# A change to a kernel

A Trainium2 kernel in raw Bass. Each change is traced through the code before it is run; then its result is given, and at the end why.

## The inputs

From the reference program:

~~~python
kernel_name = 'mk_seq_postln_d1_jaxref_r8_7db3f8'
_drawn_inputs = setup_inputs
def setup_inputs(seed: int=0):
    np.random.seed(seed)
    _w = jnp.asarray
    def _L0_attn_setup():
        import jax, jax.numpy as jnp
        import numpy as np
        N_HEADS = 16
        key = jax.random.key(seed)
        ks = jax.random.split(key, 8)
        B, T, D = (2, 256, 128)
        hd, rank = (D // N_HEADS, 32)
        std = 0.02
        inp = {'x': jax.random.normal(ks[0], (B, T, D), jnp.float32), 'Wq': jax.random.normal(ks[1], (D, D), jnp.float32) * std, 'bq': jnp.zeros((D,), jnp.float32), 'Wk': jax.random.normal(ks[2], (D, D), jnp.float32) * std, 'bk': jnp.zeros((D,), jnp.float32), 'Wv': jax.random.normal(ks[3], (D, D), jnp.float32) * std, 'bv': jnp.zeros((D,), jnp.float32), 'Wo': jax.random.normal(ks[4], (D, D), jnp.float32) * std, 'bo': jnp.zeros((D,), jnp.float32), 'U': jnp.linalg.qr(jax.random.normal(ks[5], (hd, rank), jnp.float32))[0], 'V': jnp.linalg.qr(jax.random.normal(ks[6], (hd, rank), jnp.float32))[0]}
        return inp
    _L0_attn_in = _L0_attn_setup()
    def _L0_ffn_setup():
        import jax, jax.numpy as jnp
        import numpy as np
        D_MODEL = 128
        NUM_EXPERTS = 8
        HIDDEN = 512
        TOP_K = 2
        key = jax.random.key(seed)
        ks = jax.random.split(key, 6)
        x = jax.random.normal(ks[0], (2, 128, D_MODEL), dtype=jnp.float32)
        gate_w = jax.random.normal(ks[1], (NUM_EXPERTS, D_MODEL), dtype=jnp.float32) * (1.0 / np.sqrt(D_MODEL))
        w1 = jax.random.normal(ks[2], (NUM_EXPERTS, HIDDEN, D_MODEL), dtype=jnp.float32) * (1.0 / np.sqrt(D_MODEL))
        b1 = jax.random.normal(ks[3], (NUM_EXPERTS, HIDDEN), dtype=jnp.float32) * 0.01
        w2 = jax.random.normal(ks[4], (NUM_EXPERTS, D_MODEL, HIDDEN), dtype=jnp.float32) * (1.0 / np.sqrt(HIDDEN))
        b2 = jax.random.normal(ks[5], (NUM_EXPERTS, D_MODEL), dtype=jnp.float32) * 0.01
        return {'x': x, 'gate_w': gate_w, 'w1': w1, 'b1': b1, 'w2': w2, 'b2': b2}
    _L0_ffn_in = _L0_ffn_setup()
    _d = {'L0_attn_x': _L0_attn_in['x'], 'L0_attn_Wq': _L0_attn_in['Wq'], 'L0_attn_bq': _L0_attn_in['bq'], 'L0_attn_Wk': _L0_attn_in['Wk'], 'L0_attn_bk': _L0_attn_in['bk'], 'L0_attn_Wv': _L0_attn_in['Wv'], 'L0_attn_bv': _L0_attn_in['bv'], 'L0_attn_Wo': _L0_attn_in['Wo'], 'L0_attn_bo': _L0_attn_in['bo'], 'L0_attn_U': _L0_attn_in['U'], 'L0_attn_V': _L0_attn_in['V'], 'L0_ffn_gate_w': _L0_ffn_in['gate_w'], 'L0_ffn_w1': _L0_ffn_in['w1'], 'L0_ffn_b1': _L0_ffn_in['b1'], 'L0_ffn_w2': _L0_ffn_in['w2'], 'L0_ffn_b2': _L0_ffn_in['b2']}
    _x0 = _d['L0_attn_x']
    _d['L0_attn_x'] = jax.random.normal(jax.random.fold_in(jax.random.key(seed), 1), (16, 512, 128), dtype=_x0.dtype)
    del _x0
    return _d
def setup_inputs(seed=0):
    import zlib
    import numpy as np
    out = dict(_drawn_inputs(seed))
    spreads = {'L0_attn_bq': (0.0, 0.8),
     'L0_attn_bk': (0.0, 0.8),
     'L0_attn_bv': (0.0, 0.1),
     'L0_attn_bo': (0.0, 0.1)}
    factors = {'L0_attn_Wq': 8.0,
     'L0_attn_Wk': 8.0,
     'L0_attn_Wv': 3.771,
     'L0_ffn_b1': 8.0,
     'L0_ffn_b2': 8.0}
    for name, (base, spread) in spreads.items():
        noise = np.random.default_rng([zlib.crc32(name.encode()), seed]).standard_normal(out[name].shape)
        drawn = base * np.exp(spread * noise) if base else spread * noise
        out[name] = jnp.asarray(drawn.astype(out[name].dtype))
    for name, factor in factors.items():
        out[name] = (out[name] * factor).astype(out[name].dtype)
    return out
~~~

## The kernel

This version passes the check below. Parts that the changes do not touch are left out, as marked.

~~~python
import concourse.bass as bass
from concourse import mybir
import struct
from contextlib import ExitStack
B, T, D = 16, 512, 128
H, R = 16, 8
E, HID = 8, 512
P = 128
QT = T // P
HB = HID // P
EPS = 1e-5
HG = 4
UNITS = H * QT
GROUP = UNITS // HG
SLOTS = 6
PROD_ROWS = SLOTS * R
MAX_ROW = 96
STACK = MAX_ROW + 3
P_RING = 16
AV_LAG = 7
CAP = B * T + P
TILES = 2 * B * T // P + E
ROW = D + 2
TOP_STEPS = 19
V_COLS = R + 1
Q_RUNS = ((0, 0, 3), (3, 0, 2), (5, 0, 1))
K_RUNS = ((0, 0, 3), (3, 1, 2), (5, 2, 1))
def av_schedule():
    at = {}
    for j in range(UNITS // 4):
        for half, off in enumerate((0, 2) if j % QT else (1, 3)):
            last, slot = divmod(4 * j + AV_LAG + off, UNITS)
            at.setdefault(slot, []).append((j, half, bool(last)))
    return at
AV_AT = av_schedule()
Y_OUT = AV_LAG + QT * 4 - GROUP
EXPERT_AT = [UNITS - 4 * (E - e) for e in range(E)]
TWO_ONES = struct.unpack("<f", struct.pack("<I", 0x3F803F80))[0]
class Batch:
    def __init__(self, i, c):
        self.i, self.c = i, c
        self.parity = c % 2
    def __add__(self, d):
        return Batch(self.i, self.c + d)
    def count(self, per_batch, events):
        return self.i * (2 * per_batch) + (self.c * per_batch + events)
    def count_parity(self, per_batch, events):
        return self.i * per_batch + ((self.c // 2) * per_batch + events)
    def row(self):
        return self.i * (2 * T) + self.c * T
def is_first(b):
    return isinstance(b.i, int) and b.c == -2
def wait(engine, sem, value):
    if isinstance(value, int) and value <= 0:
        return
    engine.wait_ge(sem, value)
def build_layer(nc, x, wq, bq, wk, bk, wv, bv, wo, bo, u, v, gate_w, w1, b1, w2, b2, out):
    fp32, bf16 = mybir.dt.float32, mybir.dt.bfloat16
    ALU, ACT, AX = mybir.AluOpType, mybir.ActivationFunctionType, mybir.AxisListType
    SCALE = float(v.shape[1]) ** -0.5
    x_rows = x.rearrange("b t d -> (b t) d")
    out_rows = out.rearrange("b t d -> (b t) d")
    q_parts_d = [nc.dram_tensor(f"q_parts_d{n}", (3 * R, H, T), bf16, kind="Internal").ap() for n in range(2)]
    k_parts_d = [nc.dram_tensor(f"k_parts_d{n}", (3 * R, H, T), bf16, kind="Internal").ap() for n in range(2)]
    x1_d = nc.dram_tensor("x1_d", (B * T, D), fp32, kind="Internal").ap()
    routed_d = nc.dram_tensor("routed_d", (E * CAP + P, ROW), fp32, kind="Internal").ap()
    y_d = nc.dram_tensor("y_d", (2 * B * T, D), fp32, kind="Internal").ap()
    i32 = mybir.dt.int32
    top = ExitStack()
    def sem(name):
        return top.enter_context(nc.semaphore(name))
    with top:
        def sb(name, shape, dt=fp32):
            return top.enter_context(nc.sbuf_tensor(name, shape, dt))
# ... lines 75 to 95 left out
        with att:
            def asb(name, shape, dt=fp32):
                return att.enter_context(nc.sbuf_tensor(name, shape, dt))
# ... lines 99 to 113 left out
            HALF = UNITS // 2
# ... lines 115 to 130 left out
            before = asb("before", [P, P], bf16)
# ... lines 132 to 177 left out
            st_ps = [att.enter_context(nc.psum_tensor(f"st_ps{n}", [P, T], fp32)) for n in range(2)]
            sm_ps = [att.enter_context(nc.psum_tensor(f"sm_ps{n}", [P, 2, T], fp32)) for n in range(2)]
            av_ps = att.enter_context(nc.psum_tensor("av_ps", [P, T], fp32))
            misc_ps = att.enter_context(nc.psum_tensor("misc_ps", [P, T], fp32))
# ... lines 182 to 184 left out
            experts_ps, experts_copied = sem("experts_ps"), sem("experts_copied")
            cleared, cleared_pool = sem("cleared"), sem("cleared_pool")
            x_loaded = [sem(f"x_loaded{n}") for n in range(2)]
            table_step = sem("table_step")
            gate_loaded, pads_ready, pads_stored = sem("gate_loaded"), sem("pads_ready"), sem("pads_stored")
            pe_setup, dve_setup, place_ready = sem("pe_setup"), sem("dve_setup"), sem("place_ready")
            def clear_q(engine, n):
                return engine.memset(q_stack[n][0:MAX_ROW, :, :].rearrange("p h t -> p (h t)").bitcast(fp32), 0.0)
            def clear_k(engine, n):
                return engine.memset(k_stack[n][0:MAX_ROW, :, :].rearrange("p h t -> p (h t)").bitcast(fp32), 0.0)
            def ones_k(engine, n):
                return engine.memset(k_stack[n][MAX_ROW:STACK, :, :].rearrange("p h t -> p (h t)").bitcast(fp32), TWO_ONES)
            with nc.Block() as block:
                @block.sync
                def _(sp):
                    for n, w in enumerate((wq, wk, wv, wo)):
                        sp.dma_start(w_nat[:, n, :], w).then_inc(w_loaded, 16)
                    for n, w in enumerate((v, u)):
                        sp.dma_start(vu[:, n, :], w).then_inc(vu_loaded, 16)
                    for n, w in enumerate((bq, bk, bv)):
                        sp.dma_start(bcols[:, n:n + 1], w.rearrange("(p a) -> p a", a=1)).then_inc(b_loaded, 16)
                    sp.dma_start(bo_b[:, :], bo.rearrange("(a n) -> a n", a=1).to_broadcast([P, D])).then_inc(bo_loaded, 16)
                    sp.dma_start(gate_n[:, :], gate_w).then_inc(gate_loaded, 16)
                    sp.dma_start(b1_n[:, :], b1.rearrange("e (h p) -> (e h) p", p=P)).then_inc(b1_loaded, 16)
                    for n in range(2):
                        sp.dma_start(x_in[n][:, :, :], x_rows[n * T:(n + 1) * T, :].rearrange("(t p) d -> p t d", p=P)).then_inc(x_loaded[n], 16)
                    sp.wait_ge(bo_loaded, 16)
                    sp.wait_ge(pads_ready, 2)
                    sp.dma_start(routed_d[E * CAP:E * CAP + P, :], pad_rows[:, :]).then_inc(pads_stored, 16)
                    sp.wait_ge(pads_stored, 16)
# ... lines 215 to 275 left out
                def _(dve):
                    dve.wait_ge(pe_setup, 1)
                    nc.vector.tensor_copy(vu_rep[:, :, :].rearrange("p a r -> p (a r)"), misc_ps[:, 0:2 * R]).then_inc(dve_setup, 1)
                    dve.wait_ge(dve_setup, 1)
                    dve.wait_ge(const_ready, 3)
                    mask_h = head_mask[:, :].unsqueeze(1).to_broadcast([P, R, H])
                    mask_r = head_mask[:, :].unsqueeze(2).to_broadcast([P, H, R])
                    nc.vector.tensor_tensor(v_rh[:, :, :], vu_rep[:, 0, :].unsqueeze(2).to_broadcast([P, R, H]), mask_h, ALU.mult).then_inc(dve_setup, 1)
                    nc.vector.tensor_tensor(v_hr[:, :, :], vu_rep[:, 0, :].unsqueeze(1).to_broadcast([P, H, R]), mask_r, ALU.mult).then_inc(dve_setup, 1)
                    nc.vector.tensor_tensor(u_hr[:, :, :], vu_rep[:, 1, :].unsqueeze(1).to_broadcast([P, H, R]), mask_r, ALU.mult).then_inc(dve_setup, 1)
                    dve.wait_ge(b_loaded, 48)
                    nc.vector.tensor_copy(bv_wide[:, :], bcols[:, 2:3].to_broadcast([P, P])).then_inc(dve_setup, 1)
                    dve.wait_ge(pe_setup, 2)
                    nc.vector.tensor_copy(wo_nt[:, :], st_ps[0][:, 0:P]).then_inc(dve_setup, 1)
                    nc.vector.tensor_copy(gate_t[:, :], st_ps[1][:, 0:E]).then_inc(dve_setup, 1)
                    nc.vector.tensor_copy(experts[:, :, B1], st_ps[1][:, E:E + E * HB].rearrange("p (e h) -> p e h", h=HB)).then_inc(dve_setup, 1)
                    dve.wait_ge(place_ready, 2)
                    nc.vector.tensor_copy(tile_no[:, :], tile_no_i[:, :]).then_inc(dve_setup, 1)
                    nc.vector.memset(one_row[:, :], 1.0).then_inc(dve_setup, 1)
                    nc.vector.tensor_copy(place_f[:, :, :], place_i[:, :, :]).then_inc(dve_setup, 1)
                    nc.vector.memset(av_ps[:, :], 0.0).then_inc(dve_setup, 1)
                @block.scalar
                def _(act):
                    act.wait_ge(pe_setup, 3)
                    for n, w in enumerate((wq_t, wk_t, wv_t)):
                        nc.scalar.activation(w[:, :], sm_ps[0][:, 0, n * P:(n + 1) * P], ACT.Copy)
                    act.wait_ge(pe_setup, 4)
                    nc.scalar.activation(bq_c[:, :], sm_ps[1][:, 0, 0:1], ACT.Copy, scale=SCALE)
                    nc.scalar.activation(bk_c[:, :], sm_ps[1][:, 0, 1:2], ACT.Copy)
                    nc.scalar.activation(bv_b[:, :], sm_ps[1][:, 0, P:2 * P], ACT.Copy)
                    act.wait_ge(pe_setup, 5)
                    nc.scalar.activation(wo_t[:, :], sm_ps[1][:, 1, 0:P], ACT.Copy)
# ... lines 308 to 313 left out
            S = {n: sem(n) for n in names.split()}
# ... lines 315 to 319 left out
            LOADS = (len(K_RUNS) + len(Q_RUNS)) * 16
# ... lines 321 to 328 left out
            def split_q(engine, queue, n):
                queue.wait_ge(S["q_sb"], n.count(1, 1))
                wait(queue, S["parts_stored"], n.count(32, 0))
                wait(queue, S["split_done"], n.count(2, 0))
                split(engine, queue, q_f[:, :], q_parts, rest[:, :], zeros[:, :], S["qpart_ready"], lambda k: n.count(3, k), S["split_done"])
            def split_k(engine, queue, n):
                queue.wait_ge(S["k_sb"], n.count(1, 1))
                queue.wait_ge(S["split_done"], n.count(2, 1))
                split(engine, queue, k_f[:, :], k_parts, rest[:, :], zeros[:, :], S["kpart_ready"], lambda k: n.count(3, k), S["split_done"])
            def schedule(engine, body):
                def flags(n):
                    return 0 <= n < B, 0 <= n + 1 < B, n + 2 < B, 0 <= n - 1 < B, 0 <= n - 2 < B
                for n in range(-2, 3):
                    body(Batch(0, n), *flags(n))
                with engine.Fori(1, B // 2 - 2) as i:
                    for c in (1, 2):
                        body(Batch(i, c), *flags(2 + c))
                for n in range(B - 3, B + 2):
                    body(Batch(0, n), *flags(n))
            with nc.Block() as block:
# ... lines 349 to 495 left out
                        def y_out(n, hg):
                            act.wait_ge(S["av_done"], n.count(16, 4 * hg + 4))
                            wait(act, S["yt_done"], n.count(HG, hg - 1))
                            nc.scalar.activation(y_sb[hg % 2][:, :], av_ps[:, :], ACT.Copy).then_inc(S["y_ready"], 1)
# ... lines 500 to 536 left out
                            if cur:
                                act.wait_ge(S["st_done"], b.count(UNITS, s + 1))
                                if s % 4 == 0:
                                    wait(act, S["av_done"], b.count(16, s // 4 - P_RING // 4 + 1))
                                nc.scalar.activation(probs[:, s % P_RING, :], st_ps[s % 2][:, :], ACT.Exp).then_inc(S["exp_done"], 1)
                    schedule(act, body)
                @block.vector
                def _(dve):
                    def body(b, cur, nxt, proj, prev, prev2):
                        n1, n2, p1, p2 = b + 1, b + 2, b + -1, b + -2
                        def neg(n, half):
                            dve.wait_ge(S["maxt_done"], n.count(2, half + 1))
                            wait(dve, S["maxsplit_done"], n.count(2, half - 1))
                            nc.vector.tensor_scalar(neg_max[half][:, :], misc_ps[0:HALF, 0:P], -1.0, None, ALU.mult).then_inc(S["negmax_sb"], 1)
                        def y_normalise(n, hg):
                            dve.wait_ge(S["yt_done"], n.count(HG, hg + 1))
                            ps = misc_ps[:, :].rearrange("p (t g c) -> p t g c", t=QT, g=HG)
                            nc.vector.reciprocal(inv_sum[:, hg, :, :], ps[:, :, :, R]).then_inc(S["yn_inv"], 1)
                            dve.wait_ge(S["yn_inv"], n.count(HG, hg + 1))
                            wait(dve, S["ynt_done"], n.count(1, 0))
                            nc.vector.tensor_tensor(y_norm[:, :, HG * hg:HG * hg + HG, :], ps[:, :, :, 0:R],
                                                    inv_sum[:, hg, :, :].unsqueeze(3).to_broadcast([P, QT, HG, R]), ALU.mult).then_inc(S["yn_sb"], 1)
                        def layernorm(n):
                            dve.wait_ge(S["wo_done"], n.count(1, 1))
                            dve.wait_ge(S["xbo_ready"], n.count(1, 1))
                            nc.vector.tensor_tensor(res[:, :, :].rearrange("p t d -> p (t d)"), misc_ps[:, :],
                                                    x_bo[:, :, :].rearrange("p t d -> p (t d)"), ALU.add).then_inc(S["res_ready"], 1)
                            dve.wait_ge(S["res_ready"], n.count(1, 1))
                            for t in range(QT):
                                nc.vector.bn_stats(stats[:, t, :], res[:, t, :]).then_inc(S["stats_ready"], 1)
                        def moments(n):
                            for t in range(QT):
                                nc.vector.bn_aggr(mean_var[:, t, :], stats[:, t, :]).then_inc(S["mv_ready"], 1)
                        def scale_out(n):
                            dve.wait_ge(S["rstd_ready"], n.count(1, 1))
                            wait(dve, x1_stored[n.parity], n.count_parity(16, 0))
                            wait(dve, scattered[n.parity], n.count_parity(8 * 16, 0))
                            for t in range(QT):
                                nc.vector.tensor_scalar(rows[n.parity][0][:, t, 0:D], res[:, t, :], mean_var[:, t, 0:1], rstd[:, t:t + 1],
                                                        ALU.subtract, ALU.mult).then_inc(S["x1_ready"], 1)
                        def choose(n, k):
                            lg = misc_ps[:, 0:QT * E].rearrange("p (t e) -> p t e", e=E)
                            wide = lambda t: t[:, :].unsqueeze(2).to_broadcast([P, QT, E])
                            ch, rw = chosen[n.parity], rows[n.parity]
                            if k == 0:
                                dve.wait_ge(S["logits_done"], n.count(1, 1))
                            else:
                                dve.wait_ge(S["top_step"], n.count(TOP_STEPS, max(k - 1, 1)))
                            if k == 0:
                                step = nc.vector.tensor_reduce(top_logit[:, :], lg, AX.X, ALU.max)
                            elif k == 1:
                                step = nc.vector.tensor_tensor(logits[:, :, :], lg, wide(top_logit), ALU.subtract)
                                step.then_inc(S["logits_sb"], 1)
                                return
                            elif k == 2:
                                step = nc.vector.tensor_reduce(gate_sum[:, :], exps[:, :, :], AX.X, ALU.add)
                            elif k == 3:
                                step = nc.vector.reciprocal(gate_inv[:, :], gate_sum[:, :])
                            elif k == 4:
                                step = nc.vector.tensor_tensor(gate_p[:, :, :], exps[:, :, :], wide(gate_inv), ALU.mult)
                            elif k in (5, 11):
                                w = k // 11
                                step = nc.vector.tensor_reduce(best[w][:, :], (gate_p, others)[w][:, :, :], AX.X, ALU.max)
                            elif k in (6, 12):
                                w = k // 12
                                step = nc.vector.tensor_tensor(tied[:, :, :], (gate_p, others)[w][:, :, :], wide(best[w]), ALU.is_equal)
                            elif k in (7, 13):
                                step = nc.vector.tensor_tensor(tied_w[:, :, :], tied[:, :, :], prefer[:, :, :], ALU.mult)
                            elif k in (8, 14):
                                step = nc.vector.tensor_reduce(first[:, :], tied_w[:, :, :], AX.X, ALU.max)
                            elif k in (9, 15):
                                step = nc.vector.tensor_tensor(ch[k // 15][:, :, :], tied_w[:, :, :], wide(first), ALU.is_equal)
                            elif k == 10:
                                step = nc.vector.scalar_tensor_tensor(others[:, :, :], ch[0][:, :, :], -2.0, gate_p[:, :, :], ALU.mult, ALU.add)
                            elif k == 16:
                                step = nc.vector.tensor_tensor(pair_sum[:, :], best[0][:, :], best[1][:, :], ALU.add)
                            elif k == 17:
                                step = nc.vector.reciprocal(pair_inv[:, :], pair_sum[:, :])
                            elif k in (18, 19):
                                step = nc.vector.tensor_tensor(rw[k - 18][:, :, D], best[k - 18][:, :], pair_inv[:, :], ALU.mult)
                            elif k == 20:
                                step = nc.vector.tensor_tensor(chosen_any[n.parity][:, :, :], ch[0][:, :, :], ch[1][:, :, :], ALU.add)
                                step.then_inc(S["choice_done"], 1)
                                return
                            step.then_inc(S["top_step"], 1)
                        def route(n, k):
                            ch, rw = chosen[n.parity], rows[n.parity]
                            before_tile = misc_ps[:, 0:QT * E].rearrange("p (t e) -> p t e", e=E)
                            if k == 0:
                                dve.wait_ge(S["rank_done"], n.count(1, 1))
                            if k > 0:
                                dve.wait_ge(S["slot_step"], n.count(8, k))
                            if k == 7:
                                wait(dve, S["place_next"], n.count(1, 0))
                            if k == 0:
                                step = nc.vector.tensor_tensor(slot[:, :, :], before_tile, next_row[:, :].unsqueeze(1).to_broadcast([P, QT, E]), ALU.add)
                            elif k == 1:
                                step = nc.vector.tensor_tensor(next_row[:, :], misc_ps[:, QT * E:(QT + 1) * E], next_row[:, :], ALU.add)
                            elif k in (2, 4):
                                step = nc.vector.tensor_tensor(slot_of[:, :, :], slot[:, :, :], ch[k // 4][:, :, :], ALU.mult)
                            elif k in (3, 5):
                                step = nc.vector.tensor_reduce(slot_f[:, k // 5, :], slot_of[:, :, :], AX.X, ALU.add)
                            elif k == 6:
                                step = nc.vector.tensor_copy(slot_i[n.parity][:, :, :], slot_f[:, :, :])
                            elif k == 7:
                                for w in range(2):
                                    step = nc.vector.tensor_copy(rw[w][:, :, D + 1].bitcast(i32), place_f[:, w, :])
                                    if w == 0:
                                        step.then_inc(S["place_out"], 1)
                            elif k == 8:
                                step = nc.vector.tensor_scalar(place_f[:, :, :], place_f[:, :, :], float(T), None, ALU.add)
                                step.then_inc(S["place_next"], 1)
                                return
                            step.then_inc(S["slot_step"], 1)
                        for s in range(UNITS):
                            if s == 4 and cur:
                                neg(b, 1)
                            if 26 <= s <= 34 and prev2:
                                route(p2, s - 26)
                            if s == 52 and prev:
                                choose(p1, 0)
                                choose(p1, 1)
                            if s == 56 and prev:
                                dve.wait_ge(S["exps_sb"], p1.count(1, 1))
                            if s >= 56 and prev:
                                choose(p1, s - 54)
                            if s <= 10 and prev2:
                                choose(p2, s + 10)
                            if s == 17 and prev:
                                y_normalise(p1, 3)
                            if s == 23 and prev:
                                layernorm(p1)
                            if s == 30 and cur:
                                y_normalise(b, 0)
                            if s == 34 and nxt:
                                dve.wait_ge(S["v_done"], n1.count(1, 1))
                                wait(dve, S["av_done"], b.count(16, 0))
                                nc.vector.tensor_tensor(v_one[n1.parity][:, :, :, 0:R], misc_ps[:, :].rearrange("p (t h r) -> p t h r", t=QT, h=H),
                                                        bv_b[:, :].rearrange("p (h r) -> p h r", h=H).unsqueeze(1).to_broadcast([P, QT, H, R]),
                                                        ALU.add).then_inc(S["v_sb"], 1)
                            if s == 36 and prev:
                                scale_out(p1)
                            if s == 39 and nxt:
                                neg(n1, 0)
                            if s == 44 and cur:
                                y_normalise(b, 1)
                            if s == 59 and cur:
                                y_normalise(b, 2)
                            if s == 25 and prev:
                                dve.wait_ge(S["stats_ready"], p1.count(QT, QT))
                            if nxt and s % 2 == 1:
                                dve.wait_ge(S["sm_done"], n1.count(32, s // 2 + 1))
                                if s % HALF == 1:
                                    wait(dve, S["maxt_done"], b.count(2, s // HALF + 1))
                                nc.vector.tensor_reduce(row_max[:, s - 1:s + 1], sm_ps[(s // 2) % 2][:, :, :], AX.X, ALU.max).then_inc(S["red_done"], 1)
                            if s == 25 and prev:
                                moments(p1)
                    clear_k(nc.vector, 0).then_inc(cleared, 1)
                    split_q(nc.vector, dve, Batch(0, 0))
                    split_k(nc.vector, dve, Batch(0, 0))
                    for clear in (clear_q, clear_k, ones_k):
                        clear(nc.vector, 1).then_inc(cleared, 1)
                    schedule(dve, body)
                    def step(n, instruction):
                        instruction.then_inc(table_step, 1)
                        dve.wait_ge(table_step, n)
                    step(1, nc.vector.tensor_copy(next_row_i[:, :], next_row[0:1, :]))
                    step(2, nc.vector.tensor_tensor(count_e[:, :], next_row[0:1, :], row_base[:, :], ALU.subtract))
                    step(3, nc.vector.tensor_scalar(tiles_i[:, 0, :], count_e[:, :], float(P - 1), None, ALU.add))
                    step(4, nc.vector.tensor_scalar(tiles_i[:, 1, :], tiles_i[:, 0, :], P.bit_length() - 1, None, ALU.arith_shift_right))
                    step(5, nc.vector.tensor_copy(tiles_of[:, :], tiles_i[:, 1, :]))
                    step(6, nc.vector.tensor_tensor_scan(last_tile[:, :], one_row[:, :], tiles_of[:, :], 0.0, ALU.mult, ALU.add))
                    step(7, nc.vector.tensor_scalar(jump[:, :], tiles_of[:, :], float(-P), float(CAP), ALU.mult, ALU.add))
                    step(8, nc.vector.tensor_tensor(past[:, :, :], last_tile[:, :].unsqueeze(1).to_broadcast([1, TILES, E]),
                                                    tile_no[:, :].unsqueeze(2).to_broadcast([1, TILES, E]), ALU.is_le))
                    step(9, nc.vector.tensor_reduce(table_f[:, 0, :], past[:, :, :], AX.X, ALU.add))
                    step(10, nc.vector.tensor_scalar(tile_expert[:, :], table_f[:, 0, :], float(E - 1), None, ALU.min))
                    step(11, nc.vector.tensor_tensor(past_jump[:, :, :], past[:, :, :], jump[:, :].unsqueeze(1).to_broadcast([1, TILES, E]), ALU.mult))
                    step(12, nc.vector.tensor_reduce(table_f[:, 1, :], past_jump[:, :, :], AX.X, ALU.add))
                    step(13, nc.vector.scalar_tensor_tensor(table_f[:, 2, :], tile_no[:, :], float(P), table_f[:, 1, :], ALU.mult, ALU.add))
                    nc.vector.tensor_scalar(tile_row[:, :], table_f[:, 2, :], float(E * CAP), None, ALU.min).then_inc(table_step, 1)
                @block.gpsimd
                def _(pool):
                    def body(b, cur, nxt, proj, prev, prev2):
                        n1, n2, p1, p2 = b + 1, b + 2, b + -1, b + -2
                        def split_max(n, half):
                            pool.wait_ge(S["negmax_sb"], n.count(2, half + 1))
                            wait(pool, maxrow_loaded[half], n.count(48, 0))
                            wait(pool, S["maxsplit_done"], n.count(2, half))
                            split(nc.gpsimd, pool, neg_max[half][:, :], max_parts[half], max_rest[:, :], zeros[0:HALF, 0:P], S["maxpart_ready"],
                                  lambda k: n.count(6, 3 * half + k), S["maxsplit_done"])
                        if cur:
                            split_max(b, 1)
                        if prev:
                            pool.wait_ge(xres_loaded[p1.parity], p1.count_parity(16, 16))
                            wait(pool, S["res_ready"], p1.count(1, 0))
                            nc.gpsimd.tensor_tensor(x_bo[:, :, :], x_res[p1.parity][:, :, :], bo_b[:, :].unsqueeze(1).to_broadcast([P, QT, D]),
                                                    ALU.add).then_inc(S["xbo_ready"], 1)
                        if proj and not is_first(b):
                            split_q(nc.gpsimd, pool, n2)
                        if prev:
                            pool.wait_ge(S["mv_ready"], p1.count(QT, QT))
                            nc.gpsimd.tensor_tensor(var_eps[:, :], mean_var[:, :, 1], eps_t[:, :], ALU.add).then_inc(S["vareps_ready"], 1)
                            pool.wait_ge(S["vareps_ready"], p1.count(1, 1))
                            wait(pool, S["x1_ready"], p1.count(QT, 0))
                            nc.gpsimd.tensor_tensor(rstd[:, :], var_eps[:, :], neg_half[:, :], ALU.pow).then_inc(S["rstd_ready"], 1)
                        if proj and not is_first(b):
                            split_k(nc.gpsimd, pool, n2)
                        if prev2:
                            pool.wait_ge(S["place_out"], p2.count(1, 1))
                            pool.wait_ge(S["slot_step"], p2.count(8, 8))
                            pool.wait_ge(S["copied"], p2.count(1, 1))
                        if nxt:
                            split_max(n1, 0)
                        if prev2:
                            for w in range(2):
                                for t in range(QT):
                                    nc.gpsimd.indirect_dma_start(
                                        routed_d, bass.IndirectOffsetOnAxis(ap=slot_i[p2.parity][:, w, t:t + 1], axis=0),
                                        rows[p2.parity][w][:, t, :], None).then_inc(scattered[p2.parity], 16)
                    for clear in (clear_q, ones_k):
                        clear(nc.gpsimd, 0).then_inc(cleared_pool, 1)
                    schedule(pool, body)
                @block.sync
                def _(sp):
                    def body(b, cur, nxt, proj, prev, prev2):
                        n1, n2, p1, p2 = b + 1, b + 2, b + -1, b + -2
                        row_of = {n: sp.snap(n.row()) if not isinstance(n.i, int) else n.row() for n in (n2, b, p1)}
                        def tokens(dram, n):
                            return dram[bass.ds(row_of[n], T), :].rearrange("(t p) d -> p t d", p=P)
                        def max_rows(n, half):
                            sp.wait_ge(S["maxsplit_done"], n.count(2, half + 1))
                            for part in range(3):
                                sp.dma_start(q_stack[n.parity][MAX_ROW + part:MAX_ROW + part + 1, half * H // 2:(half + 1) * H // 2, :].rearrange("a h (t p) -> a (h t) p", p=P),
                                             max_parts[half][:, part, :]).then_inc(maxrow_loaded[half], 16)
                        def stacks(n, hg):
                            heads = slice(HG * hg, HG * hg + HG)
                            for slot, part, count in K_RUNS:
                                source = k_parts_d[n.parity][part * R:(part + 1) * R, heads, :].rearrange("(c r) h t -> c r h t", c=1)
                                sp.dma_start(k_stack[n.parity][slot * R:(slot + count) * R, heads, :],
                                             source.to_broadcast([count, R, HG, T])).then_inc(stack_loaded[hg], 16)
                            for slot, part, count in Q_RUNS:
                                sp.dma_start(q_stack[n.parity][slot * R:(slot + count) * R, heads, :],
                                             q_parts_d[n.parity][part * R:(part + count) * R, heads, :]).then_inc(stack_loaded[hg], 16)
                        if is_first(b):
                            sp.wait_ge(cleared, 1)
                            sp.wait_ge(cleared_pool, 2)
                        if is_first(p1):
                            sp.wait_ge(cleared, 4)
                        if proj and not is_first(b) and not is_first(p1):
                            wait(sp, S["xt_done"], b.count(1, 1))
                            sp.dma_start(x_in[n2.parity][:, :, :], tokens(x_rows, n2)).then_inc(x_loaded[n2.parity], 16)
                        if nxt:
                            wait(sp, S["sm_done"], b.count(32, 32))
                            stacks(n1, HG - 1)
                        if cur:
                            wait(sp, S["xbo_ready"], p1.count(1, 0))
                            sp.dma_start(x_res[b.parity][:, :, :], tokens(x_rows, b)).then_inc(xres_loaded[b.parity], 16)
                            max_rows(b, 1)
                        if proj:
                            for parts_d, parts, done in ((q_parts_d, q_parts, 1), (k_parts_d, k_parts, 2)):
                                sp.wait_ge(S["split_done"], n2.count(2, done))
                                sp.dma_start(parts_d[n2.parity].rearrange("(s r) h t -> s (r h) t", r=R).rearrange("s p t -> p s t"),
                                             parts[:, :, :]).then_inc(S["parts_stored"], 16)
                        if prev:
                            sp.wait_ge(S["x1_ready"], p1.count(QT, QT))
                            sp.dma_start(tokens(x1_d, p1), rows[p1.parity][0][:, :, 0:D]).then_inc(x1_stored[p1.parity], 16)
                        if nxt:
                            max_rows(n1, 0)
                        if proj:
                            sp.wait_ge(S["parts_stored"], n2.count(32, 32))
                            stacks(n2, 0)
                            stacks(n2, 1)
                            wait(sp, S["sm_done"], n1.count(32, 24))
                            stacks(n2, 2)
                        if is_first(b):
                            sp.dma_start(w1_n, w1.rearrange("e (h p) d -> p (e h) d", p=P)).then_inc(experts_loaded, 16)
                            sp.dma_start(w2_n, w2.rearrange("e d h -> d e h")).then_inc(experts_loaded, 16)
                            sp.dma_start(experts[:, :, B2], b2.rearrange("(a e) d -> a e d", a=1).to_broadcast([P, E, D])).then_inc(b2_loaded, 16)
                    schedule(sp, body)
                    sp.wait_ge(b2_loaded, 16)
                    sp.wait_ge(table_step, 1)
                    for e in range(E):
                        end = sp.value_load(next_row_i[0:1, e:e + 1], min_val=e * CAP, max_val=e * CAP + B * T)
                        sp.dma_start(routed_d[bass.ds(end, P), :], pad_rows[:, :]).then_inc(pads_stored, 16)
                    sp.wait_ge(pads_stored, 16 + 16 * E)
                    for n in range(2):
                        sp.wait_ge(x1_stored[n], 16 * (B // 2))
                        sp.wait_ge(scattered[n], B // 2 * 8 * 16)
        moe, fin = ExitStack(), ExitStack()
        x1_sb = fin.enter_context(nc.sbuf_tensor("x1_sb", [P, B, QT, D], fp32))
        x1_back = sem("x1_back")
        with moe:
            def msb(name, shape, dt=fp32):
                return moe.enter_context(nc.sbuf_tensor(name, shape, dt))
            RING = 8
            x_rows_sb = [msb(f"x_rows_sb{n}", [P, ROW]) for n in range(RING)]
            xt_sb = [msb(f"xt_sb{n}", [P, P]) for n in range(2)]
            w_cur = [msb(f"w_cur{n}", [P, B2.stop]) for n in range(4)]
            hidden = [msb(f"hidden{n}", [P, HB, P]) for n in range(4)]
            hidden_r = [msb(f"hidden_r{n}", [P, HB, P]) for n in range(4)]
            y_bias = [msb(f"y_bias{n}", [P, D]) for n in range(2)]
            y_out = [msb(f"y_out{n}", [P, D]) for n in range(RING)]
            up_ps = [moe.enter_context(nc.psum_tensor(f"up_ps{n}", [P, HID], fp32)) for n in range(4)]
            down_ps = [moe.enter_context(nc.psum_tensor(f"down_ps{n}", [P, D], fp32)) for n in range(2)]
            xt_ps = [moe.enter_context(nc.psum_tensor(f"xt_ps{n}", [P, P], fp32)) for n in range(2)]
            names = "xt_done xt_out w_copied up_done biased relu_out down_done y_bias_done y_done"
            M = {n: sem("moe_" + n) for n in names.split()}
            rows_loaded = [sem(f"rows_loaded{n}") for n in range(RING)]
            y_scattered = [sem(f"y_scattered{n}") for n in range(RING)]
            def loop_tiles(engine, step):
                for u in range(RING):
                    step(0, u)
                with engine.Fori(1, TILES // RING - 1) as i:
                    for u in range(RING):
                        step(i, u)
                for u in range(RING):
                    step(TILES // RING - 1, u)
            def before_last(i, u):
                return (i, u - 2) if u >= 2 else (i - 1, u + RING - 2)
            with nc.Block() as block:
                @block.sync
                def _(sp):
                    def load(i, u):
                        row = sp.value_load(tile_row[0:1, bass.ds(i * RING + u, 1)], min_val=0, max_val=E * CAP)
                        wait(sp, y_scattered[u], i * 16)
                        sp.dma_start(x_rows_sb[u][:, :], routed_d[bass.ds(row, P), :]).then_inc(rows_loaded[u], 16)
                        if isinstance(i, int) and i:
                            per_tile = B // RING
                            for b in range(u * per_tile, (u + 1) * per_tile):
                                sp.dma_start(x1_sb[:, b, :, :], x1_d[b * T:(b + 1) * T, :].rearrange("(t p) d -> p t d", p=P)).then_inc(x1_back, 16)
                    loop_tiles(sp, load)
                    for n in range(RING):
                        sp.wait_ge(y_scattered[n], 16 * (TILES // RING))
                @block.tensor
                def _(pe):
                    def x_transpose(i, u):
                        pe.wait_ge(rows_loaded[u], i * 16 + 16)
                        wait(pe, M["xt_out"], i * RING + (u - 1))
                        nc.tensor.transpose(xt_ps[u % 2][:, :], x_rows_sb[u][:, 0:D], ident[:, :]).then_inc(M["xt_done"], 1)
                    def up(i, u):
                        pe.wait_ge(M["xt_out"], i * RING + (u + 1))
                        pe.wait_ge(M["w_copied"], i * RING + (u + 1))
                        wait(pe, M["biased"], i * RING + (u - 3))
                        for h in range(HB):
                            last = nc.tensor.matmul(up_ps[u % 4][:, h * P:(h + 1) * P], w_cur[u % 4][:, h * P:(h + 1) * P], xt_sb[u % 2][:, :],
                                                    start=True, stop=True)
                        last.then_inc(M["up_done"], 1)
                    def down(i, u):
                        pe.wait_ge(M["relu_out"], i * RING + (u + 1))
                        wait(pe, M["y_bias_done"], i * RING + (u - 1))
                        for h in range(HB):
                            last = nc.tensor.matmul(down_ps[u % 2][:, :], hidden_r[u % 4][:, h, :],
                                                    w_cur[u % 4][:, HID + h * D:HID + (h + 1) * D],
                                                    start=(h == 0), stop=(h == HB - 1))
                        last.then_inc(M["down_done"], 1)
                    def step(i, u):
                        pi, pu = before_last(i, u)
                        ni, nu = (i, u + 1) if u < RING - 1 else (i + 1, 0)
                        has_last = not (isinstance(i, int) and i == 0 and u < 2)
                        has_next = not (isinstance(i, int) and i == TILES // RING - 1 and u == RING - 1)
                        if has_next:
                            x_transpose(ni, nu)
                        up(i, u)
                        if has_last:
                            down(pi, pu)
                    x_transpose(0, 0)
                    loop_tiles(pe, step)
                    for u in (RING - 2, RING - 1):
                        down(TILES // RING - 1, u)
                @block.scalar
                def _(act):
                    def copy_w(i, u):
                        e = act.value_load(tile_expert[0:1, bass.ds(i * RING + u, 1)], min_val=0, max_val=E - 1)
                        wait(act, M["y_bias_done"], i * RING + (u - 3))
                        nc.scalar.activation(w_cur[u % 4][:, :], experts[:, bass.ds(e, 1), :].rearrange("p a h -> p (a h)"),
                                             ACT.Copy).then_inc(M["w_copied"], 1)
                    def step(i, u):
                        if not (isinstance(i, int) and i == TILES // RING - 1 and u == RING - 1):
                            copy_w(*((i, u + 1) if u < RING - 1 else (i + 1, 0)))
                        act.wait_ge(M["biased"], i * RING + (u + 1))
                        wait(act, M["down_done"], i * RING + (u - 3))
                        nc.scalar.activation(hidden_r[u % 4][:, :, :], hidden[u % 4][:, :, :], ACT.Relu).then_inc(M["relu_out"], 1)
                    copy_w(0, 0)
                    loop_tiles(act, step)
                @block.vector
                def _(dve):
                    def x_out(i, u):
                        dve.wait_ge(M["xt_done"], i * RING + (u + 1))
                        wait(dve, M["up_done"], i * RING + (u - 1))
                        nc.vector.tensor_copy(xt_sb[u % 2][:, :], xt_ps[u % 2][:, :]).then_inc(M["xt_out"], 1)
                    def y(i, u):
                        dve.wait_ge(M["down_done"], i * RING + (u + 1))
                        wait(dve, M["y_done"], i * RING + (u - 1))
                        nc.vector.tensor_tensor(y_bias[u % 2][:, :], down_ps[u % 2][:, :], w_cur[u % 4][:, B2],
                                                ALU.add).then_inc(M["y_bias_done"], 1)
                    def step(i, u):
                        pi, pu = before_last(i, u)
                        ni, nu = (i, u + 1) if u < RING - 1 else (i + 1, 0)
                        has_last = not (isinstance(i, int) and i == 0 and u < 2)
                        has_next = not (isinstance(i, int) and i == TILES // RING - 1 and u == RING - 1)
                        if has_next:
                            x_out(ni, nu)
                        dve.wait_ge(M["up_done"], i * RING + (u + 1))
                        wait(dve, M["relu_out"], i * RING + (u - 3))
                        nc.vector.tensor_tensor(hidden[u % 4][:, :, :], up_ps[u % 4][:, :].rearrange("p (h t) -> p h t", t=P),
                                                w_cur[u % 4][:, B1].unsqueeze(2).to_broadcast([P, HB, P]),
                                                ALU.add).then_inc(M["biased"], 1)
                        if has_last:
                            y(pi, pu)
                    x_out(0, 0)
                    loop_tiles(dve, step)
                    for u in (RING - 2, RING - 1):
                        y(TILES // RING - 1, u)
                @block.gpsimd
                def _(pool):
                    def weight(i, u):
                        pool.wait_ge(M["y_bias_done"], i * RING + (u + 1))
                        wait(pool, y_scattered[u], i * 16)
                        wait(pool, M["y_done"], i * RING + u)
                        nc.gpsimd.tensor_tensor(y_out[u][:, :], y_bias[u % 2][:, :], x_rows_sb[u][:, D:D + 1].to_broadcast([P, D]),
                                                ALU.mult).then_inc(M["y_done"], 1)
                    def scatter(u):
                        nc.gpsimd.indirect_dma_start(y_d, bass.IndirectOffsetOnAxis(ap=x_rows_sb[u][:, D + 1:D + 2].bitcast(i32), axis=0),
                                                     y_out[u][:, :], None, bounds_check=2 * B * T - 1, oob_is_err=False).then_inc(y_scattered[u], 16)
                    def step(i, u):
                        weight(i, u)
                        if not (isinstance(i, int) and i == 0 and u == 0):
                            scatter((u - 1) % RING)
                    loop_tiles(pool, step)
                    pool.wait_ge(M["y_done"], TILES)
                    scatter(RING - 1)
        with fin:
            def fsb(name, shape, dt=fp32):
                return fin.enter_context(nc.sbuf_tensor(name, shape, dt))
# ... lines 972 to 980 left out
            F = {n: sem("fin_" + n) for n in "sum res stats mv ve rstd shift out".split()}
# ... lines 982 to 991 left out
            def last_batch(i, u):
                if u:
                    return i, u - 1
                return None if isinstance(i, int) and i == 0 else (i - 1, 3)
            def batch_rows(dram, first, engine):
                if not isinstance(first, int):
                    first = engine.snap(first)
                return dram[bass.ds(first, T), :].rearrange("(t p) d -> p t d", p=P)
            with nc.Block() as block:
                @block.sync
                def _(sp):
                    def load(i, u):
                        sources = [batch_rows(y_d, (i * 4 + u) * T + w * B * T, sp) for w in range(2)]
                        wait(sp, F["sum"], i * 4 + (u - 3))
                        for w in range(2):
                            sp.dma_start(y_in[u][w][:, :, :], sources[w]).then_inc(f_loaded[u], 16)
                    loop_batches(sp, load)
                @block.gpsimd
                def _(pool):
                    def rstd_of(i, u):
                        pool.wait_ge(F["mv"], (i * 4 + (u + 1)) * QT)
                        nc.gpsimd.tensor_tensor(f_ve[u % 2][:, :], f_mv[u % 2][:, :, 1], eps_t[:, :], ALU.add).then_inc(F["ve"], 1)
                        pool.wait_ge(F["ve"], i * 4 + (u + 1))
                        wait(pool, F["out"], (i * 4 + (u - 1)) * QT)
                        nc.gpsimd.tensor_tensor(f_rstd[u % 2][:, :], f_ve[u % 2][:, :], neg_half[:, :], ALU.pow).then_inc(F["rstd"], 1)
                    def step(i, u):
                        pool.wait_ge(f_loaded[u], i * 32 + 32)
                        wait(pool, F["res"], i * 4 + (u - 1))
                        nc.gpsimd.tensor_tensor(f_sum[u % 2][:, :, :], y_in[u][0][:, :, :], y_in[u][1][:, :, :], ALU.add).then_inc(F["sum"], 1)
                        if last_batch(i, u):
                            rstd_of(*last_batch(i, u))
                    loop_batches(pool, step)
                    rstd_of(B // 4 - 1, 3)
                @block.vector
                def _(dve):
                    def shift_of(i, u):
                        dve.wait_ge(F["rstd"], i * 4 + (u + 1))
                        wait(dve, F["out"], (i * 4 + (u - 1)) * QT)
                        wait(dve, F["shift"], i * 4 + u)
                        nc.vector.scalar_tensor_tensor(f_shift[u % 2][:, :], f_mv[u % 2][:, :, 0], -1.0, f_rstd[u % 2][:, :],
                                                       ALU.mult, ALU.mult).then_inc(F["shift"], 1)
                    def step(i, u):
                        dve.wait_ge(F["sum"], i * 4 + (u + 1))
                        wait(dve, F["out"], (i * 4 + (u - 3)) * QT)
                        rows = x1_sb[:, bass.ds(i * 4 + u, 1), :, :].rearrange("p b t d -> p (b t) d")
                        nc.vector.tensor_tensor(f_res[u][:, :, :], f_sum[u % 2][:, :, :], rows, ALU.add).then_inc(F["res"], 1)
                        dve.wait_ge(F["res"], i * 4 + (u + 1))
                        wait(dve, F["mv"], (i * 4 + u) * QT)
                        for t in range(QT):
                            nc.vector.bn_stats(f_stats[:, t, :], f_res[u][:, t, :]).then_inc(F["stats"], 1)
                        dve.wait_ge(F["stats"], (i * 4 + (u + 1)) * QT)
                        if last_batch(i, u):
                            shift_of(*last_batch(i, u))
                        for t in range(QT):
                            nc.vector.bn_aggr(f_mv[u % 2][:, t, :], f_stats[:, t, :]).then_inc(F["mv"], 1)
                    dve.wait_ge(x1_back, 16 * B)
                    loop_batches(dve, step)
                    shift_of(B // 4 - 1, 3)
                @block.scalar
                def _(act):
                    def store(i, u, rows):
                        act.wait_ge(F["out"], (i * 4 + (u + 1)) * QT)
                        act.dma_start(rows, f_out[u][:, :, :]).then_inc(f_stored[u], 16)
                    def step(i, u):
                        if last_batch(i, u):
                            last_i, last_u = last_batch(i, u)
                            rows = batch_rows(out_rows, (last_i * 4 + last_u) * T, act)
                        act.wait_ge(F["shift"], i * 4 + (u + 1))
                        wait(act, f_stored[u], i * 16)
                        for t in range(QT):
                            nc.scalar.activation(f_out[u][:, t, :], f_res[u][:, t, :], ACT.Identity, bias=f_shift[u % 2][:, t:t + 1],
                                                 scale=f_rstd[u % 2][:, t:t + 1]).then_inc(F["out"], 1)
                        if last_batch(i, u):
                            store(last_i, last_u, rows)
                    loop_batches(act, step)
                    store(B // 4 - 1, 3, batch_rows(out_rows, (B - 1) * T, act))
                    for n in range(4):
                        act.wait_ge(f_stored[n], 16 * (B // 4))
_INS = ["L0_attn_x", "L0_attn_Wq", "L0_attn_bq", "L0_attn_Wk", "L0_attn_bk", "L0_attn_Wv", "L0_attn_bv", "L0_attn_Wo",
        "L0_attn_bo", "L0_attn_U", "L0_attn_V", "L0_ffn_gate_w", "L0_ffn_w1", "L0_ffn_b1", "L0_ffn_w2", "L0_ffn_b2"]
def kernel(**inputs):
# ... lines 1073 to 1077 left out
    for name in _INS:
        a = np.ascontiguousarray(inputs[name])
        arrays[name] = a
        args.append(nc.dram_tensor(name, a.shape, mybir.dt.from_np(a.dtype), kind="ExternalInput").ap())
    args.append(nc.dram_tensor("out", (B, T, D), mybir.dt.float32, kind="ExternalOutput").ap())
# ... lines 1083 to 1085 left out
~~~

## The check

Each version is built for the chip and then run in the instruction-level simulator with its race detector on. The run must end, and the outputs must be finite and agree with the reference within bounds. A version can fail by a data race, a semaphore race, a deadlock, NaN or inf, wrong values, a read of memory that it has not written, or a refusal by the build. The simulator fills memory that was never written with NaN and refuses most reads of bytes that still belong to an earlier tile. The race detector takes semaphore waits and drains, with what follows from them, as order. Queue order serves between TensorE's matmuls and transposes, except in the row-tile case below; on another engine it does not order a compute instruction's write after an earlier compute instruction's read, whatever the distance. It also counts as data races, when nothing orders them, two engines on one PSUM bank and 32-partition quadrant, reads included; two matmuls from different row tiles of one tiling mode into one bank and quadrant; and two Pool instructions in which different Q7 cores both read or both write the same 16 partitions, the cores being counted from each operand's start partition. A wait on an engine's compute instruction covers its earlier compute instructions. Most reads of SBUF or PSUM bytes last written under another tensor's name are refused, padding included.

## Change 1, to the kernel above

~~~diff
--- before.py
+++ after.py
@@ -694,8 +694,7 @@
                     clear_k(nc.vector, 0).then_inc(cleared, 1)
                     split_q(nc.vector, dve, Batch(0, 0))
                     split_k(nc.vector, dve, Batch(0, 0))
-                    for clear in (clear_q, clear_k, ones_k):
-                        clear(nc.vector, 1).then_inc(cleared, 1)
+                    clear_k(nc.vector, 1).then_inc(cleared, 1)
                     schedule(dve, body)
                     def step(n, instruction):
                         instruction.then_inc(table_step, 1)
@@ -754,8 +753,9 @@
                                     nc.gpsimd.indirect_dma_start(
                                         routed_d, bass.IndirectOffsetOnAxis(ap=slot_i[p2.parity][:, w, t:t + 1], axis=0),
                                         rows[p2.parity][w][:, t, :], None).then_inc(scattered[p2.parity], 16)
-                    for clear in (clear_q, ones_k):
-                        clear(nc.gpsimd, 0).then_inc(cleared_pool, 1)
+                    for n in range(2):
+                        for clear in (clear_q, ones_k):
+                            clear(nc.gpsimd, n).then_inc(cleared_pool, 1)
                     schedule(pool, body)
                 @block.sync
                 def _(sp):
@@ -782,7 +782,8 @@
                             sp.wait_ge(cleared, 1)
                             sp.wait_ge(cleared_pool, 2)
                         if is_first(p1):
-                            sp.wait_ge(cleared, 4)
+                            sp.wait_ge(cleared, 2)
+                            sp.wait_ge(cleared_pool, 4)
                         if proj and not is_first(b) and not is_first(p1):
                             wait(sp, S["xt_done"], b.count(1, 1))
                             sp.dma_start(x_in[n2.parity][:, :, :], tokens(x_rows, n2)).then_inc(x_loaded[n2.parity], 16)
~~~

### Trace

1. The diff, hunk by hunk.
- Hunk 1 (Vector): `clear_q(1)` and `ones_k(1)` leave the DVE prologue and `clear_k(nc.vector, 1)` stays. Touches `q_stack[1]`, `k_stack[1]`, `cleared`.
- Hunk 2 (Pool): the prologue runs `clear_q`, `ones_k` for n = 0 and n = 1. Touches `q_stack[1][0:96]`, `k_stack[1][96:99]`, `cleared_pool`.
- Hunk 3 (SP): under `is_first(p1)`, `cleared >= 4` becomes `cleared >= 2` plus `cleared_pool >= 4`.

2. Counts. DVE: `clear_k(0)` takes `cleared` to 1 and `clear_k(1)` to 2, the final value. Pool: `clear_q(0)` 1, `ones_k(0)` 2, `clear_q(1)` 3, `ones_k(1)` 4. `is_first(b)` holds at b.c = -2, with waits `cleared >= 1` and `cleared_pool >= 2`. `is_first(p1)` holds at b.c = -1, with waits 2 and 4. Both are reached. These prologue memsets wait on nothing, apart from the DVE splits ahead of `clear_k(1)`, which are unchanged. The printed lines give no deadlock.

3. Can different increments meet a wait? Each semaphore has one producer engine. `cleared_pool >= 2` is met by `ones_k(0)`, still the second Pool instruction, since n is the outer loop. The check's rule says a wait on an engine's compute instruction covers its earlier compute instructions, so value 2 covers both parity-0 clears and value 4 covers all four. The increments to 3 and 4 come from the same queue. No semaphore race appears.

4. First users of the parity-1 stacks. At b.c = -2, `flags(-2)` gives cur false, nxt false, proj true, so only `stacks(n2, 0..2)` run, with n2.c = 0, parity 0. At b.c = -1, nxt and proj are true: `stacks(n1, 3)` and `max_rows(n1, 0)` go to parity 0, and `stacks(n2, 0..2)` with n2.c = 1 write `k_stack[1][0:48]` and `q_stack[1][0:48]`. These follow `sp.wait_ge(cleared, 2)` and `sp.wait_ge(cleared_pool, 4)` at the top of that body. The sequencer holds at the wait before it issues those DMAs, so write-after-write on `q_stack[1]` is ordered. `max_rows` for parity 1 writes partitions 96..98 of `q_stack[1]` later on the same queue.

5. Readers. The PE body, which reads the stacks, is left out. Any PE read of parity 1 that needs loaded data has to wait on `stack_loaded`, whose DMAs were issued after the SP waits. That chain carries rows 48..95 (zeros) and `k_stack[1][96:99]` (ones) as written. It is the only printed consumer of these semaphores. A hidden `cleared >= 4` would hang, but no printed line shows one.

6. Cross-engine writes on `k_stack[1]`. DVE writes partitions 0..95 and Pool writes 96..98, which are disjoint bytes in SBUF. No PSUM operand reaches Pool: the stacks are DMA destinations in `stacks`, and DMA cannot reach PSUM. The memsets use fp32 views starting at partitions 0 and 96, which are legal for Pool.

7. Pool neighbours and the Q7 rule. The rule concerns two Pool instructions in which different cores both write the same 16 partitions, cores being counted from each operand's start partition.
- `clear_q(n)` starts at partition 0 with 96 partitions: cores 0..5 on groups 0..5.
- `ones_k(n)` starts at 96: counted from its start, core 0 writes group 6 (96..111).
- New pairs: `clear_q(0)` and `clear_q(1)` have the same core on each group. `ones_k(0)` and `ones_k(1)` both put core 0 on group 6. `ones_k(0)` against `clear_q(1)` is group 6 against groups 0..5, with no overlap.

8. Does a later Pool instruction write group 6 with core 6, unordered against `ones_k(1)`?
- At b.c = -2 the Pool body runs nothing, because `is_first(b)` skips the splits.
- At b.c = -1, `split_q(nc.gpsimd, pool, n2)` writes `q_parts` and `rest` from partition 0, apparently over 128 partitions, so core 6 writes group 6.
- Its waits with n.c = 1 are `q_sb >= 2`, `parts_stored >= 32` and `split_done >= 2`.
- `parts_stored` reaches 32 from SP's two DMAs at b.c = -2. Those follow `cleared_pool >= 2`, which covers `ones_k(0)` only.
- `cleared_pool >= 4` is waited in SP body -1, after those DMAs. `split_done >= 2` comes from DVE's batch-0 splits, which do not depend on Pool.
- `q_sb >= 2` is the projection of batch 1. `x_in[1]` was loaded in the setup block, and at b.c = -1 the `x_in` DMA is skipped. In the printed lines it does not follow the new SP wait.

9. The PE and ACT projection lines and `split` are left out. A chain could exist if the batch-1 projection waited on work fed by `stacks(n1, 3)` or `max_rows(n1, 0)` in SP body -1. The printed code shows none. So `ones_k(1)` (core 0, partitions 96..98) and the first write of `split_q` (core 6, partitions 96..111) have no printed order. The Trainium skill, GPSIMD Engine Reference, states that consecutive Pool instructions are no barrier between Q7 cores. The old code had `ones_k(0)` ordered via `parts_stored`; the new `ones_k(1)` falls outside that chain.

10. Weighing. Counts, DMA order and initialisation close. The open item is the cross-core Pool write pair of steps 8 and 9, which the check counts as a data race by 16-partition group. A hidden wait behind `q_sb`, or a detector needing byte overlap, would let it pass. The forecast is a data race.

Verdict before the run: it fails with a data race (chance of passing: 42 in 100).

### Result

The version failed with a data race.

~~~text
RaceCondition: Serialization hazard (Pool instruction with Q7 core 0 writing SBUF partitions 96-111 then Pool instruction with Q7 core 6 writing SBUF partitions 96-111): the earlier instruction is Pool instruction #52 and engine Pool is only synchronized with Pool instructions through #50 when the current instruction issues; two Q7 cores both reading, or both writing, the same 16 SBUF partitions at the same time can corrupt data and hang the Pool engine (seen on trn2 hardware). Make the Pool engine wait for the earlier instruction's completion before it issues the current one.
Earlier instruction:
I-8032 :  PL Memset out=[dt.float32@k_stack1_set+393216:[[4096, 3], [1, 4096]]] mode=Const constant=1065369472  update:S[cleared_pool]++1
Current instruction:
I-8036 :  PL TensorTensor wait:S[split_done]>=2 out=[dt.bfloat16@q_parts_set:[[1536, 128], [1, 512]]] in=[dt.float32@q_f_set:[[512, 128], [1, 512]], dt.float32@zeros_set:[[512, 128], [1, 512]]] op=AluOpType.add  update:S[qpart_ready]++1
~~~

## Trying a fix

Steps 8 and 9 found it: #52 is `ones_k(1)`, core 0 on partitions 96-111, and the TensorTensor is `split_q`'s first write to `q_parts`, core 6. Pool is synchronized only through #50, `ones_k(0)`. Pool needs its own wait for `cleared_pool` 4 before `schedule(pool, body)`.

~~~diff
--- before.py
+++ after.py
@@ -757,4 +757,5 @@
                         for clear in (clear_q, ones_k):
                             clear(nc.gpsimd, n).then_inc(cleared_pool, 1)
+                    pool.wait_ge(cleared_pool, 4)
                     schedule(pool, body)
                 @block.sync
~~~

The four prologue memsets bring `cleared_pool` to exactly 4, so the new wait ends and covers `ones_k(1)` before any Pool body instruction. The memsets wait on nothing, so no deadlock cycle forms. Inside the prologue no two cores write one group. SP's waits at 2 and 4 stay valid. The remaining risk is a second fault that this stop hid, for instance a left-out wait on the old `cleared` count. Chance of passing: 92 in 100.

The patched version passed the check.

The run confirms that `pool.wait_ge(cleared_pool, 4)` closes the fault and that no second one stood behind it in the check; no left-out wait on the old `cleared` count stopped the run. The patched version was not run on a chip. The patch cures the fault with a real completion wait and keeps the whole change. It gives up only the overlap of the last prologue memsets with the Pool body.

## Why change 1 failed

The check sets the rule: two Pool instructions in which different cores both read or both write one 16-partition group need an order, even on disjoint bytes. In the original kernel the only `ones_k` on Pool was the one for n = 0, and SP's `cleared_pool >= 2` followed by `parts_stored >= 32` on Pool covered it; the message bears this chain out, since Pool is synchronized through #50, which is `ones_k(0)`. The new `cleared_pool >= 4` holds back SP, not Pool. The message says that such a pair can corrupt data and hang the Pool engine, as seen on trn2.

The trace in hindsight. Step 8 decided it: it found the first Pool write over partitions 96-111 and showed that the printed waits (2, 32, 2) stop short of `ones_k(1)`.

Steps 8 and 9 rested on left-out lines (`split`, the projection) and guessed "apparently over 128 partitions", which the message confirms for `q_parts`. Step 5 rested on the unseen PE body.

Both doubts of step 10 are settled: no hidden wait behind `q_sb` covers the pair, and the detector needs no byte overlap. The patched version keeps the final value of `cleared` at 2 and runs to the end, so the hidden `cleared >= 4` that step 5 considered does not exist.

To carry over. When an instruction is moved onto Pool, count the cores from each operand's start partition, and find the Pool instructions before and after it in which a different core reads a 16-partition group that it reads, or writes one that it writes. For each such pair, check that a wait chain ending on Pool, or a drain of Pool between the two, covers the completion of the earlier instruction before the later one issues, since a wait on SP alone does not.
